# A change to a kernel

A Trainium2 kernel in raw Bass. Each change is traced through the code before it is run; then its result is given, and at the end why.

## The inputs

From the reference program:

~~~python
kernel_name = 'mk_macaron_d1_jaxref_r8_b28879'
_drawn_inputs = setup_inputs
def setup_inputs(seed: int=0):
    np.random.seed(seed)
    _w = jnp.asarray
    def _L0_attn_setup():
        import jax, jax.numpy as jnp
        import numpy as np
        D_MODEL = 256
        D_HEAD = 128
        N_HEADS = 16
        D_LATENT = 64
        B = 2
        S = 256
        key = jax.random.key(seed)
        ks = jax.random.split(key, 6)
        sc = 0.02
        return {'x': jax.random.normal(ks[0], (B, S, D_MODEL), jnp.float32), 'W_down': jax.random.normal(ks[1], (D_LATENT, D_MODEL), jnp.float32) * sc, 'W_uk': jax.random.normal(ks[2], (N_HEADS * D_HEAD, D_LATENT), jnp.float32) * sc, 'W_uv': jax.random.normal(ks[3], (N_HEADS * D_HEAD, D_LATENT), jnp.float32) * sc, 'W_q': jax.random.normal(ks[4], (N_HEADS * D_HEAD, D_MODEL), jnp.float32) * sc, 'W_o': jax.random.normal(ks[5], (D_MODEL, N_HEADS * D_HEAD), jnp.float32) * sc}
    _L0_attn_in = _L0_attn_setup()
    def _L0_ffn_setup():
        import jax, jax.numpy as jnp
        import numpy as np
        import math
        NUM_EXPERTS = 12
        TOP_K = 2
        CAP_FACTOR = 1.25
        key = jax.random.key(seed)
        k0, k1, k2, k3, k4 = jax.random.split(key, 5)
        B, S, H, F = (4, 512, 256, 32)
        hidden_states = jax.random.normal(k0, (B, S, H), jnp.float32)
        gate_w = jax.random.normal(k1, (NUM_EXPERTS, H), jnp.float32) * 0.02
        w1 = jax.random.normal(k2, (NUM_EXPERTS, F, H), jnp.float32) * 0.02
        w2 = jax.random.normal(k3, (NUM_EXPERTS, H, F), jnp.float32) * 0.02
        w3 = jax.random.normal(k4, (NUM_EXPERTS, F, H), jnp.float32) * 0.02
        return dict(hidden_states=hidden_states, gate_w=gate_w, w1=w1, w2=w2, w3=w3)
    _L0_ffn_in = _L0_ffn_setup()
    _d = {'L0_attn_x': _L0_attn_in['x'], 'L0_attn_W_down': _L0_attn_in['W_down'], 'L0_attn_W_uk': _L0_attn_in['W_uk'], 'L0_attn_W_uv': _L0_attn_in['W_uv'], 'L0_attn_W_q': _L0_attn_in['W_q'], 'L0_attn_W_o': _L0_attn_in['W_o'], 'L0_ffn_gate_w': _L0_ffn_in['gate_w'], 'L0_ffn_w1': _L0_ffn_in['w1'], 'L0_ffn_w2': _L0_ffn_in['w2'], 'L0_ffn_w3': _L0_ffn_in['w3']}
    _x0 = _d['L0_attn_x']
    _d['L0_attn_x'] = jax.random.normal(jax.random.fold_in(jax.random.key(seed), 1), (2, 512, 256), dtype=_x0.dtype)
    del _x0
    return _d
def setup_inputs(seed=0):
    import zlib
    import numpy as np
    out = dict(_drawn_inputs(seed))
    spreads = {}
    factors = {'L0_attn_W_down': 7.206,
     'L0_attn_W_uk': 8.0,
     'L0_attn_W_uv': 6.324,
     'L0_attn_W_q': 8.0,
     'L0_attn_W_o': 6.436,
     'L0_ffn_gate_w': 8.0,
     'L0_ffn_w1': 8.0,
     'L0_ffn_w2': 8.0,
     'L0_ffn_w3': 8.0}
    for name, (base, spread) in spreads.items():
        noise = np.random.default_rng([zlib.crc32(name.encode()), seed]).standard_normal(out[name].shape)
        drawn = base * np.exp(spread * noise) if base else spread * noise
        out[name] = jnp.asarray(drawn.astype(out[name].dtype))
    for name, factor in factors.items():
        out[name] = (out[name] * factor).astype(out[name].dtype)
    return out
~~~

## The kernel

This version passes the check below. Parts that the changes do not touch are left out, as marked.

~~~python
import concourse.bass as bass
from concourse import mybir
from contextlib import ExitStack
def bass_macaron_moe_mla_moe(
    nc: bass.Bass,
    x_in: bass.AP,
    W_down: bass.AP,
    W_uk: bass.AP,
    W_uv: bass.AP,
    W_q: bass.AP,
    W_o: bass.AP,
    gate_w: bass.AP,
# ... lines 13 to 16 left out
):
# ... lines 18 to 24 left out
    P = 128
    B, SEQ, D = x_in.shape
    T = B * SEQ
    NB = T // P
    SB = SEQ // P
    DC = D // P
    HALF = T // 2
# ... lines 32 to 36 left out
    CAP = -(-T * 5 // (E * 4))
    LAT = W_down.shape[0]
    H = W_uk.shape[0] // P
    NP = H // 2
    SCALE = 1.0 / float(P) ** 0.5
    EPS = 1e-5
    HUGE = 1.5e38
    HEAD_UNITS = [[(0, 2, 0), (0, 0, 3 * P)], [(0, 3, 0)], [(0, 1, 0), (1, 1, 2 * P)],
                  [(1, 2, 0), (1, 0, 3 * P)], [(1, 3, 0)]]
# ... lines 46 to 53 stand in the diff
    ND, NPE = len(BY_DMA), len(BY_PE)
    PROBS = 5
    OUT_BANK = [2, 0, 1, 7, 3, 2, 5, 4]
    x_d = x_in.rearrange("b s d -> (b s) d").rearrange("(n p) d -> p n d", p=P)
    out_d = out.rearrange("b s d -> (b s) d").rearrange("(n p) d -> p n d", p=P)
    ctx = ExitStack()
    with ctx:
        def sb(name, shape, dt):
            return ctx.enter_context(nc.sbuf_tensor(name, shape, dt))
        def sem(name):
            return ctx.enter_context(nc.semaphore(name))
# ... lines 65 to 72 left out
        X = sb("X", [P, NB, D], F32)
        xn = sb("xn", [P, NB, D], F32)
        xT = sb("xT", [P, DC, HALF], F32)
        xT_hi = sb("xT_hi", [P, DC, T], FP16)
        xT_lo = sb("xT_lo", [P, DC, T], FP16)
        st = sb("st", [P, NB, 6], F32)
        mv = sb("mv", [P, NB, 2], F32)
# ... lines 80 to 86 stand in the diff
        cT_flat = cT[:, :, :, :, :].rearrange("p i a n t -> p (i a n t)")
        taken = [0]
        def within_cT(size, dt):
            at = taken[0]
            taken[0] += size * (2 if dt == F32 else 1)
            assert taken[0] <= NP * 2 * NB * P
            piece = cT_flat[:, at:taken[0]]
            return piece.bitcast(F32) if dt == F32 else piece
        hT_hi = within_cT(FC * T, BF16).rearrange("p (j t) -> p j t", j=FC)
        hT_lo = within_cT(FC * T, BF16).rearrange("p (j t) -> p j t", j=FC)
# ... lines 97 to 108 left out
        wgtT = sb("wgtT", [P, T], BF16)
        w1n = within_cT(FC * D, F32).rearrange("p (j d) -> p j d", j=FC)
        w3n = within_cT(FC * D, F32).rearrange("p (j d) -> p j d", j=FC)
        w2n = within_cT(DC * EF, F32).rearrange("p (c f) -> p c f", c=DC)
        gaten = sb("gaten", [E, D], F32)
        wdn = sb("wdn", [LAT, D], F32)
# ... lines 115 to 117 left out
        w1T = [sb("w1T_hi", [P, DC, EF], BF16), sb("w1T_lo", [P, DC, EF], BF16)]
        w3T = [sb("w3T_hi", [P, DC, EF], BF16), sb("w3T_lo", [P, DC, EF], BF16)]
        w2T = [sb("w2T_hi", [P, FC, D], BF16), sb("w2T_lo", [P, FC, D], BF16)]
        wdT = [sb("wdT_hi", [P, DC, 2, LAT], BF16), sb("wdT_lo", [P, DC, 2, LAT], BF16)]
        wuk = within_cT(H * LAT, F32).rearrange("p (h l) -> p h l", h=H)
        wuv = within_cT(H * LAT, F32).rearrange("p (h l) -> p h l", h=H)
        wqo = sb("wqo", [P, 2, H * D], F32)
# ... lines 125 to 135 stand in the diff
        latT_lo = sb("latT_lo", [P, T], BF16)
        lat = sb("lat", [P, NB, 2 * LAT + 1], BF16)
        stage = sb("stage", [P, 2, T], BF16)
        prob = sb("prob", [P, PROBS, SEQ], F32)
        prob_hl = sb("prob_hl", [P, 2, 2, SEQ], FP16)
        turned = sb("turned", [P, 2, 2, SEQ], FP16)
        pT_hi = sb("pT_hi", [P, 2, SEQ], FP16)
        pT_lo = sb("pT_lo", [P, 2, SEQ], FP16)
        nmax = sb("nmax", [P, UNITS, 2], F32)
        rsum = sb("rsum", [P, B, SB], F32)
        craw = sb("craw", [P, B, SB, LAT], F32)
        cst = sb("cst", [P, B, SB, LAT], F32)
# ... lines 148 to 190 left out
        wuv_lo = sem("wuv_lo")
        n_ps = sem("n_ps")
        n_hi = sem("n_hi")
        n_lo = sem("n_lo")
        lat_ps = sem("lat_ps")
        lat_hi = sem("lat_hi")
        lat_lo = sem("lat_lo")
# ... lines 198 to 204 stand in the diff
        prob_hi = sem("prob_hi")
        prob_lo = sem("prob_lo")
        prob_turned = [sem(f"prob_turned{r}") for r in range(2)]
        turned_used = sem("turned_used")
        pT_ps = sem("pT_ps")
        pThi_ready = sem("pThi_ready")
        pTlo_ready = sem("pTlo_ready")
# ... lines 212 to 219 left out
        cT_early = sem("cT_early")
        cT_mid = sem("cT_mid")
        cT_last = [sem(f"cT_last{b}") for b in range(B)]
# ... lines 223 to 226 left out
        def weight_splits():
            for n, wT in enumerate((w1T, w3T)):
                for c in range(DC):
                    yield bank[2 * n + c][:, 0:EF], [t[:, c, :] for t in wT]
            yield bank[4][:, 0:2 * D], [t[:, 0:2, :].rearrange("p j d -> p (j d)") for t in w2T]
            yield bank[5][:, 0:D], [t[:, 2, :] for t in w2T]
            src = bank[5][:, D:D + DC * LAT].rearrange("p (c l) -> p c l", c=DC)
            yield src.unsqueeze(2).to_broadcast([P, DC, 2, LAT]), [t[:, :, :, :] for t in wdT]
        N_W = 2 * DC + 3
        GATE_AT = D + DC * LAT
        def tokens(t):
            return slice(t * HALF, (t + 1) * HALF)
        def blk(n):
            return slice(n * P, (n + 1) * P)
        def in_order(units, i, j):
            assert j % UNITS in units
            return i * len(units) + (j // UNITS * len(units) + units.index(j % UNITS))
        def beyond(i, j):
            return isinstance(i, int) and i * UNITS + j >= NP * UNITS
        @block.sync
        def _(sp):
            sp.dma_start(X[:, 0:HB // 2, :], x_d[:, 0:HB // 2, :]).then_inc(ld["x0"], 16)
            sp.dma_start(w3n[:, :, :], w3.rearrange("e f d -> (e f) d").rearrange("(j p) d -> p j d", p=P)).then_inc(ld["w3"], 16)
            sp.dma_start(gaten[:, :], gate_w).then_inc(ld["gate"], 16)
            for c in range(DC):
                sp.dma_start(w2n[:, c, :].rearrange("p (e f) -> p e f", e=E),
                             w2[:, blk(c), :].rearrange("e p f -> p e f")).then_inc(ld["w2"], 16)
            sp.dma_start(wdn[:, :], W_down).then_inc(ld["wd"], 16)
            sp.dma_start(wq, W_q.rearrange("(h p) d -> p h d", p=P)).then_inc(ld["wq"], 16)
            sp.dma_start(wuk[:, :, :], W_uk.rearrange("(h p) l -> p h l", p=P)).then_inc(ld["wuk"], 16)
# ... lines 257 to 302 stand in the diff
            sp.wait_ge(stored, 16 * NB)
        @block.gpsimd
        def _(pool):
            nc.gpsimd.memset(onesb[:, :], 1.0).then_inc(ones_ready, 1)
            nc.gpsimd.memset(ident[:, :], 0.0)
            nc.gpsimd.memset(tri[:, :], 1.0)
            nc.gpsimd.memset(maskneg[:, :], 0.0)
            nc.gpsimd.memset(sel[:, :, :], 0.0)
            nc.gpsimd.memset(lat[:, :, LAT:LAT + 1], 1.0)
# ... lines 312 to 330 left out
            def ffn(L):
                for c in range(DC):
                    pool.wait_ge(xT_32[L], c + 1)
                    nc.gpsimd.tensor_tensor(xT_lo[:, c, tokens(0)], xT[:, c, :], xT_hi[:, c, tokens(0)],
# ... lines 335 to 344 left out
                for s in (0, 1, 3):
                    t, j = divmod(s, FC)
                    pool.wait_ge(hThi_ready[L], s + 1)
                    nc.gpsimd.tensor_tensor(hT_lo[:, j, tokens(t)], g[:, j, tokens(t)], hT_hi[:, j, tokens(t)],
# ... lines 349 to 355 left out
            def divide_context(i, side, b):
                of_head = slice(LAT * side, LAT * (side + 1))
                pool.wait_ge(rsum_ready, i * (2 * B) + (side * B + b + 1))
                pool.wait_ge(ctx_free, i * (2 * B) + (side * B + B + b + 1))
                nc.gpsimd.tensor_tensor(cst[:, b, :, :], craw[:, b, :, :],
                                        rsum[:, b, :].unsqueeze(2).to_broadcast([P, SB, LAT]), ALU.mult).then_inc(cst_ready, 1)
                pool.wait_ge(cst_ready, i * (2 * B) + (side * B + b + 1))
                hi, lo = (c[:, bass.ds(i, 1), SB * b:SB * (b + 1), of_head].rearrange("p i n l -> p (i n) l") for c in (c_hi, c_lo))
                nc.gpsimd.tensor_copy(hi, cst[:, b, :, :]).then_inc(chi_ready, 1)
                pool.wait_ge(chi_ready, i * (2 * B) + (side * B + b + 1))
                nc.gpsimd.tensor_tensor(lo, cst[:, b, :, :], hi, ALU.subtract).then_inc(clo_ready, 1)
            def low_part(i, j):
                d = in_order(BY_DMA, i, j)
# ... lines 369 to 375 stand in the diff
                low_part(0, j)
            with pool.Fori(0, NP - 1) as i:
                low_part(i, 8)
                divide_context(i, 0, 0)
                low_part(i, UNITS + 1)
                divide_context(i, 0, 1)
                low_part(i, UNITS + 3)
# ... lines 383 to 385 left out
            low_part(NP - 1, 8)
            for b in range(B):
                divide_context(NP - 1, 0, b)
            ffn(1)
        @block.scalar
        def _(act):
# ... lines 392 to 398 left out
            def split_xT(L, t):
                for c in range(DC):
                    act.wait_ge(xT_ps[2 * L], DC * t + c + 1)
                    nc.scalar.copy(xT_hi[:, c, tokens(t)], bank[6 - 2 * t + c][:, :]).then_inc(xThi_ready[2 * L], 1)
# ... lines 403 to 405 left out
            def ffn(L):
# ... lines 407 to 411 left out
                def silu(s):
                    t, j = divmod(s, FC)
                    act.wait_ge(z_ready[L], s + 1)
                    nc.scalar.activation(g[:, j, tokens(t)], g[:, j, tokens(t)], ACT.Silu).then_inc(silu_ready[L], 1)
                def split_h(s):
                    t, j = divmod(s, FC)
                    act.wait_ge(hw_ready[L], s + 1)
                    nc.scalar.copy(hT_hi[:, j, tokens(t)], g[:, j, tokens(t)]).then_inc(hThi_ready[L], 1)
# ... lines 420 to 441 left out
            for k, (src, dst) in enumerate(weight_splits()):
# ... lines 443 to 456 left out
            for k in range(2 * DC):
                t, c = divmod(k, DC)
                act.wait_ge(xT_ps[1], k + 1)
                nc.scalar.copy(xT_hi[:, c, tokens(t)], bank[k][:, :]).then_inc(xThi_ready[1], 1)
            def split_woT(k):
                act.wait_ge(woT_ps, k + 1)
                nc.scalar.copy(woT[0][:, 2 * k:2 * k + 2, :].rearrange("p h d -> p (h d)"), bank[4 + k % 3][:, :]).then_inc(woT_hi, 1)
            def split_N(k):
                act.wait_ge(n_ps, k + 1)
# ... lines 466 to 472 stand in the diff
                u = j % UNITS
                act.wait_ge(max_ready, i * UNITS + (j + 1))
                if (u - PROBS) % UNITS in BY_DMA and not (isinstance(i, int) and i == 0 and j < PROBS):
                    act.wait_ge(prob_lo, in_order(BY_DMA, i, j - PROBS) + 1)
                for n, (b, q, at) in enumerate(HEAD_UNITS[u % HU]):
                    cols = slice(at, at + P * (q + 1))
                    last = nc.scalar.activation(prob[:, u % PROBS, cols], bank[SCORE_BANK[u]][:, cols], ACT.Exp,
                                                bias=nmax[:, u, n:n + 1])
                last.then_inc(prob_ready, 1)
            def high_part(i, j):
# ... lines 483 to 489 stand in the diff
                r = BY_PE.index(j % UNITS) % 2
                act.wait_ge(pT_ps, n + 1)
                nc.scalar.copy(pT_hi[:, r, :], bank[3 + r][:, :]).then_inc(pThi_ready, 1)
            def attention_step(i, j, queries=True):
                if not beyond(i, j + LEAD - 1):
# ... lines 495 to 502 stand in the diff
                split_woT(k)
            split_queries(0, 0)
            for k in range(3, 8):
                split_woT(k)
            for t in range(2):
                act.wait_ge(lat_ps, t + 1)
                nc.scalar.copy(latT_hi[:, tokens(t)], bank[t][:, :]).then_inc(lat_hi, 1)
            split_queries(0, 1)
            act.wait_ge(lat_ps, 3)
            nc.scalar.copy(lat[:, :, 0:LAT], bank[2][:, :].rearrange("p (n l) -> p n l", n=NB)).then_inc(lat_hi, 1)
            for k in range(4):
                split_N(k)
            for t in range(2):
                split_queries(1, t)
            for j in range(LEAD - 1):
                exponent(0, j)
# ... lines 519 to 532 stand in the diff
                nc.scalar.copy(c_hi[:, NP - 1, SB * b:SB * (b + 1), LAT:2 * LAT], cst[:, b, :, :]).then_inc(chi_last, 1)
            split_last_context(0)
            split_last_context(1)
            layernorm_std(2, 0)
            split_xT(1, 0)
            layernorm_std(2, 1)
            ffn(1)
        @block.vector
        def _(dve):
# ... lines 542 to 570 left out
            def split_xT(L):
                for c in range(DC):
                    dve.wait_ge(xThi_ready[2 * L], DC + c + 1)
                    nc.vector.tensor_tensor(xT_lo[:, c, tokens(1)], bank[4 + c][:, :], xT_hi[:, c, tokens(1)],
                                            ALU.subtract).then_inc(xTlo_ready[2 * L], 1)
            def split_weights(ks):
                for k, (src, dst) in enumerate(weight_splits()):
# ... lines 578 to 590 left out
            def ffn(L):
                def product(s):
                    t, j = divmod(s, FC)
                    dve.wait_ge(h1_ready[L], s + 1)
                    nc.vector.tensor_tensor(g[:, j, tokens(t)], h1c[:, s % 2, :], bank[2 * (s % 2) + 1][:, :],
                                            ALU.mult).then_inc(z_ready[L], 1)
                def weigh(s):
# ... lines 598 to 600 left out
                    nc.vector.tensor_tensor(g[:, j, tokens(t)], g[:, j, tokens(t)], bank[5 + 2 * (s % 2)][:, :],
                                            ALU.mult).then_inc(hw_ready[L], 1)
                def split_h(s):
                    t, j = divmod(s, FC)
                    dve.wait_ge(hThi_ready[L], s + 1)
                    nc.vector.tensor_tensor(hT_lo[:, j, tokens(t)], g[:, j, tokens(t)], hT_hi[:, j, tokens(t)],
# ... lines 607 to 629 left out
                hi, lo = (wgt_hl[:, :, part * 2 * E:(part + 1) * 2 * E].rearrange("p n (s e) -> p s n e", s=2) for part in range(2))
# ... lines 631 to 647 left out
                for n in range(NB):
                    dve.wait_ge(y_ps[L], n + 1)
                    nc.vector.tensor_tensor(X[:, n, :], X[:, n, :], bank[n % 4][:, 0:D], ALU.add).then_inc(x_added[2 * L], 1)
# ... lines 651 to 676 left out
            for k in range(2 * DC):
                t, c = divmod(k, DC)
                dve.wait_ge(xThi_ready[1], k + 1)
                nc.vector.tensor_tensor(xT_lo[:, c, tokens(t)], bank[k][:, :], xT_hi[:, c, tokens(t)],
# ... lines 681 to 689 left out
            def split_queries(i, t):
                dve.wait_ge(u_hi, i * 2 + (t + 1))
                nc.vector.tensor_tensor(stage[:, 1, tokens(t)], bank[7][:, :], stage[:, 0, tokens(t)],
                                        ALU.subtract).then_inc(u_lo, 1)
            def row_max(i, j):
# ... lines 695 to 697 left out
                src = bank[SCORE_BANK[u]]
# ... lines 699 to 701 left out
                else:
                    for n, (b, q, at) in enumerate(parts):
                        last = nc.vector.tensor_reduce(nmax[:, u, n:n + 1], src[:, at:at + P * (q + 1)], AX.X, ALU.max, negate=True)
                last.then_inc(max_ready, 1)
            def split(i, j):
                n = in_order(BY_PE, i, j)
                r = BY_PE.index(j % UNITS) % 2
# ... lines 709 to 711 left out
            def take_context(i, side, b):
                src = bank[5 + b][:, 0:SB * (LAT + 1)].rearrange("p (q l) -> p q l", q=SB)
                dve.wait_ge(clo_ready, i * (2 * B) + (side * B + 1 + b))
                dve.wait_ge(ctx_ps, i * (2 * B) + (side * B + b + 1))
                nc.vector.reciprocal(rsum[:, b, :], src[:, :, LAT]).then_inc(rsum_ready, 1)
                nc.vector.tensor_copy(craw[:, b, :, :], src[:, :, 0:LAT]).then_inc(ctx_free, 1)
            def normalise_last(b):
                src = bank[5 + b][:, 0:SB * (LAT + 1)].rearrange("p (q l) -> p q l", q=SB)
                dve.wait_ge(clo_ready, (H - 1) * B + 1 + b)
                dve.wait_ge(ctx_ps, (H - 1) * B + b + 1)
                nc.vector.reciprocal(rsum[:, b, :], src[:, :, LAT]).then_inc(rsum_ready, 1)
                dve.wait_ge(rsum_ready, (H - 1) * B + b + 1)
                nc.vector.tensor_tensor(cst[:, b, :, :], src[:, :, 0:LAT],
                                        rsum[:, b, :].unsqueeze(2).to_broadcast([P, SB, LAT]), ALU.mult).then_inc(ctx_free, 1)
            def attention_step(i, j, queries=True):
                side, unit = divmod(j - 1, HU)
                if j and unit in LAST_UNIT:
                    take_context(i, side, LAST_UNIT.index(unit))
                if not beyond(i, j + 1) and (j + 1) % UNITS in BY_PE:
# ... lines 731 to 738 stand in the diff
            for k in range(3, 8):
                split_woT(k)
            for t in range(2):
                dve.wait_ge(lat_hi, t + 1)
                nc.vector.tensor_tensor(latT_lo[:, tokens(t)], bank[t][:, :], latT_hi[:, tokens(t)],
                                        ALU.subtract).then_inc(lat_lo, 1)
            split_queries(0, 1)
            dve.wait_ge(lat_hi, 3)
            nc.vector.tensor_tensor(lat[:, :, LAT + 1:2 * LAT + 1], bank[2][:, :].rearrange("p (n l) -> p n l", n=NB),
                                    lat[:, :, 0:LAT], ALU.subtract).then_inc(lat_lo, 1)
            nc.vector.memset(rsum[:, :, :], 0.0).then_inc(ctx_free, B)
            nc.vector.memset(cst[:, :, :, :], 0.0).then_inc(clo_ready, B)
            for k in range(4):
                split_N(k)
            for t in range(2):
                split_queries(1, t)
# ... lines 755 to 767 stand in the diff
                nc.vector.tensor_tensor(lo, cst[:, b, :, :], hi, ALU.subtract).then_inc(clo_last, 1)
            def add_attention(n):
                dve.wait_ge(attn_ps, n + 1)
                nc.vector.tensor_tensor(X[:, n, :], X[:, n, :], bank[OUT_BANK[n]][:, 0:D], ALU.add).then_inc(x_added[1], 1)
            normalise_last(0)
            split(NP - 1, UNITS - 1)
            split_last_context(0)
# ... lines 775 to 788 left out
        def _(pe):
            mm = nc.tensor.matmul
            def split_product(dst, left, right, K, start=True, stop=True):
                terms = [(0, 0, k) for k in range(K)] + [(0, 1, k) for k in range(K)] + [(1, 0, k) for k in range(K)]
                for n, (a, b, k) in enumerate(terms):
# ... lines 794 to 801 left out
            def ffn(L):
                HIDDEN = [(0, n, w, k) for n in range(2) for w in range(2) for k in range(DC)]
                HI = len(HIDDEN)
                HIDDEN += [(1, n, 0, k) for n in range(2) for k in range(DC)]
                def hidden(s, first=0, until=len(HIDDEN)):
                    t, j = divmod(s, FC)
                    for m in range(first, until):
                        part, n, w, k = HIDDEN[m]
# ... lines 810 to 815 left out
                        last = mm(bank[2 * (s % 2) + n][:, :], (w1T, w3T)[n][w][:, k, blk(j)],
                                  (xT_hi, xT_lo)[part][:, k, tokens(t)],
                                  start=(part == 0 and w == 0 and k == 0), stop=(part == 1 and k == DC - 1))
                    if until == len(HIDDEN):
                        last.then_inc(h_ps[L], 1)
                def spread(s):
# ... lines 822 to 824 left out
                    mm(bank[5 + 2 * (s % 2)][:, :], sel[:, j, :], wgtT[:, tokens(t)], start=True, stop=True).then_inc(wexp_ps[L], 1)
# ... lines 826 to 894 left out
                for n in range(NB):
# ... lines 896 to 903 left out
                    for part, wparts in ((0, (0, 1)), (1, (0,))):
                        if part:
                            pe.wait_ge(hTlo_pool[L], (2, 3)[t])
                            pe.wait_ge(hTlo_dve[L], (1, 3)[t])
                        for w in wparts:
                            for k in range(FC):
                                last = mm(bank[n % 4][:, 0:D], (hT_hi, hT_lo)[part][:, k, blk(n)], w2T[w][:, k, :],
                                          start=(part == 0 and w == 0 and k == 0), stop=(part == 1 and k == FC - 1))
# ... lines 912 to 916 left out
            for n, (wn, key) in enumerate(((w1n, "w1"), (w3n, "w3"))):
# ... lines 918 to 924 left out
            for j in range(FC):
                for c in range(DC):
                    at = (j % 2) * D + c * P
# ... lines 928 to 934 left out
            for c in range(DC):
                last = nc.tensor.transpose(bank[5][:, D + c * LAT:D + (c + 1) * LAT], wdn[:, blk(c)], ident[0:LAT, 0:LAT])
# ... lines 937 to 940 left out
            for k in range(4):
                c, hg = divmod(k, 2)
                for h in range(8):
                    last = mm(bank[4 + k][:, LAT * h:LAT * (h + 1)], wq[:, 8 * hg + h, blk(c)], wuk[:, 8 * hg + h, :], start=True, stop=True)
# ... lines 945 to 949 left out
            def transpose_W_o(k):
# ... lines 951 to 953 left out
                    pe.wait_ge(woT_lo, k - 2)
                for h in range(2):
                    for c in range(DC):
                        at = D * h + P * c
                        last = nc.tensor.transpose(bank[4 + k % 3][:, at:at + P], wo[:, c, blk(2 * k + h)], ident[:, :])
                last.then_inc(woT_ps, 1)
            def queries(i, t):
# ... lines 961 to 975 stand in the diff
                    held = HELD_BY[u] + j - u
                    if not (isinstance(i, int) and i * UNITS + held < 0):
                        pe.wait_ge(prob_ready, i * UNITS + (held + 1))
                dst = bank[SCORE_BANK[u]]
                for n, (b, q, at) in enumerate(HEAD_UNITS[u % HU]):
                    cols = slice(at, at + P * (q + 1))
                    keys = slice(SEQ * b, SEQ * b + P * (q + 1))
                    queries_of = uc[:, i * 2 + j // HU, SEQ * b + P * q:SEQ * b + P * (q + 1)]
# ... lines 984 to 987 left out
            def transposes(i, j):
                n = in_order(BY_PE, i, j)
                r = BY_PE.index(j % UNITS) % 2
                pe.wait_ge(prob_ready, i * UNITS + (j + 1))
                if not (isinstance(i, int) and n < 2):
                    pe.wait_ge(pTlo_ready, n - 1)
                for k in range(SB):
                    last = nc.tensor.transpose(bank[3 + r][:, blk(k)], prob[:, j % PROBS, blk(k)], ident[:, :])
                last.then_inc(pT_ps, 1)
            def context(i, j):
                unit, u = j % HU, j % UNITS
                if unit == 0 or unit == 2:
# ... lines 1000 to 1006 stand in the diff
                    parts = [p[:, BY_PE.index(u) % 2, :] for p in (pT_hi, pT_lo)]
                for b, q, at in HEAD_UNITS[unit]:
                    dst = bank[5 + b][:, q * (LAT + 1):(q + 1) * (LAT + 1)]
                    for k in range(q + 1):
                        n = SB * b + k
                        p_hi, p_lo = (p[:, at + P * k:at + P * (k + 1)] for p in parts)
                        mm(dst, p_hi, lat[:, n, 0:LAT + 1], start=(k == 0), stop=False)
                        mm(dst[:, 0:LAT], p_hi, lat[:, n, LAT + 1:2 * LAT + 1], start=False, stop=False)
                        last = mm(dst, p_lo, lat[:, n, 0:LAT + 1], start=False, stop=(k == q))
                if u in BY_DMA:
                    last.then_inc(turned_used, 1)
# ... lines 1018 to 1025 stand in the diff
                if not beyond(i, j + 2) and (j + 2) % UNITS in BY_PE:
                    transposes(i, j + 2)
            for k in range(3):
                transpose_W_o(k)
            pe.wait_ge(m_lo, 4)
            pe.wait_ge(xTlo_ready[1], DC)
            queries(0, 0)
            for k in range(3, 8):
                transpose_W_o(k)
            for t in range(2):
                pe.wait_ge(xTlo_ready[1], DC * (t + 1))
                split_product(bank[t][:, :],
                              lambda k: [w[:, k, :, :].rearrange("p r l -> p (r l)") for w in wdT],
                              lambda k: [xT_hi[:, k, tokens(t)], xT_lo[:, k, tokens(t)]], DC).then_inc(lat_ps, 1)
            queries(0, 1)
            for n in range(NB):
                last = split_product(bank[2][:, LAT * n:LAT * (n + 1)],
# ... lines 1043 to 1046 left out
            for k in range(4):
                pe.wait_ge(woT_lo, (2, 7, 8, 8)[k])
                for h in range(4):
                    side = h % 2
                    last = split_product(bank[3 + k][LAT * side:LAT * (side + 1), D * (h // 2):D * (h // 2 + 1)],
                                         lambda _: [w[:, 4 * k + h, :] for w in wuv_hl],
                                         lambda _: [w[:, 4 * k + h, :] for w in woT], 1)
                last.then_inc(n_ps, 1)
            for t in range(2):
                queries(1, t)
            pe.wait_ge(lat_lo, 3)
            for j in range(LEAD):
                scores(0, j)
# ... lines 1060 to 1071 stand in the diff
                for i in range(first, until):
                    for part, w in TERMS:
                        last = mm(bank[OUT_BANK[n]][:, 0:D], cT[:, i, part, n, :], Nv[w][:, i, :],
# ... lines 1075 to 1086 stand in the diff
            pe.wait_ge(cT_last[1], 16 * 2)
            for n in range(HB, NB):
                if n == NB - 1:
                    transpose_xn(2, 0, 6)
                if n == HB + 1:
                    pe.wait_ge(x_added[1], 1)
                project(n, 0, NP)
# ... lines 1094 to 1098 left out
def kernel(**inputs):
# ... lines 1100 to 1109 left out
    for i, (shape, dtype) in enumerate(_OUTS):
# ... lines 1111 to 1116 left out
~~~

## The check

Each version is built for the chip and then run in the instruction-level simulator with its race detector on. The run must end, and the outputs must be finite and agree with the reference within bounds. A version can fail by a data race, a semaphore race, a deadlock, NaN or inf, wrong values, a read of memory that it has not written, or a refusal by the build. The simulator fills memory that was never written with NaN and refuses most reads of bytes that still belong to an earlier tile.

## Change 1, to the kernel above

~~~diff
--- before.py
+++ after.py
@@ -46,8 +46,8 @@
     HU = len(HEAD_UNITS)
     UNITS = 2 * HU
     LAST_UNIT = [2, 4]
-    SCORE_BANK = [0, 1, 7, 2, 0, 1, 2, 0, 1, 2]
-    HELD_BY = [-3, -2, None, -1, 0, 1, 3, 4, 5, 6]
+    SCORE_BANK = [7, 0, 1, 2, 0, 1, 2, 0, 1, 2]
+    HELD_BY = [None, -3, -2, -1, 1, 2, 3, 4, 5, 6]
     LEAD = 7
     BY_DMA = [1, 3, 6, 8]
     BY_PE = [u for u in range(UNITS) if u not in BY_DMA]
@@ -80,7 +80,8 @@
         ve = sb("ve", [P, NB], F32)
         std = sb("std", [P, NB], F32)
         rstd = sb("rstd", [P, NB], F32)
-        ffn_buf = sb("ffn_buf", [P, 4, T], F32)
+        wide = sb("wide", [P, 2, 4 * T], F32)
+        ffn_buf = wide[:, 0, :].rearrange("p (a n) -> p a n", a=4)
         g = ffn_buf[:, 0:FC, :]
         h1c = ffn_buf[:, FC, :].rearrange("p (b n) -> p b n", b=2)
         cT = sb("cT", [P, NP, 2, NB, P], BF16)
@@ -125,11 +126,11 @@
         wq = wqo[:, 0, :].rearrange("p (h d) -> p h d", h=H)
         wo = wqo[:, 1, :].rearrange("p (c n) -> p c n", c=DC)
         uc = wqo[:, :, :].rearrange("p a n -> p (a n)").bitcast(BF16).rearrange("p (h t) -> p h t", h=H)
-        woT_buf = sb("woT_buf", [P, 2, H * D], BF16)
+        woT_buf = wide[:, 1, :].bitcast(BF16).rearrange("p (a n) -> p a n", a=2)
         woT = [woT_buf[:, part, :].rearrange("p (h d) -> p h d", h=H) for part in range(2)]
-        c_hi = woT_buf[:, :, :].rearrange("p a n -> p (a n)").rearrange("p (i n c) -> p i n c", i=NP, n=NB)
+        c_hl = wide[:, :, :].rearrange("p a n -> p (a n)").bitcast(BF16).rearrange("p (i a n c) -> p i a n c", i=NP, a=2, n=NB)
+        c_hi, c_lo = (c_hl[:, :, part, :, :] for part in range(2))
         wuv_hl = [sb("wuv_hi", [P, H, LAT], BF16), sb("wuv_lo", [P, H, LAT], BF16)]
-        c_lo = ffn_buf[:, :, :].rearrange("p a n -> p (a n)").bitcast(BF16).rearrange("p (i n c) -> p i n c", i=NP, n=NB)
         Mq = [sb("Mq_hi", [P, DC, H, LAT], BF16), sb("Mq_lo", [P, DC, H, LAT], BF16)]
         Nv = [sb("Nv_hi", [P, NP, D], BF16), sb("Nv_lo", [P, NP, D], BF16)]
         latT_hi = sb("latT_hi", [P, T], BF16)
@@ -198,7 +199,7 @@
         u_ps = sem("u_ps")
         u_hi = sem("u_hi")
         u_lo = sem("u_lo")
-        u_moved = [sem(f"u_moved{t}") for t in range(2)]
+        u_moved = sem("u_moved")
         s_ps = sem("s_ps")
         max_ready = sem("max_ready")
         prob_ready = sem("prob_ready")
@@ -257,46 +258,45 @@
             sp.dma_start(wo, W_o.rearrange("(c p) n -> p c n", p=P)).then_inc(ld["wo"], 16)
             sp.dma_start(wuv[:, :, :], W_uv.rearrange("(h p) l -> p h l", p=P)).then_inc(ld["wuv"], 16)
             sp.wait_ge(woT_hi, 8)
-            def transpose_context(i, first, until, done):
-                for part, c in enumerate((c_hi, c_lo)):
-                    sp.dma_start_transpose(cT[:, i, part, first:until, :],
-                                           c[:, i, first:until, :].rearrange("p n c -> p (n c)")).then_inc(done, 16)
-            def move_queries(i, t):
-                sp.wait_ge(u_lo, i * 2 + (t + 1))
+            def transpose_last_context(b):
+                first, until = SB * b, SB * (b + 1)
+                for part in range(2):
+                    sp.dma_start_transpose(cT[:, NP - 1, part, first:until, :],
+                                           c_hl[:, NP - 1, part, first:until, :].rearrange("p n c -> p (n c)")).then_inc(cT_last[b], 16)
+            def move_queries(i):
+                sp.wait_ge(u_lo, i * 2 + 2)
                 for side in range(2):
                     for part in range(2):
-                        sp.dma_start(uc[LAT * part:LAT * (part + 1), i * 2 + side:i * 2 + side + 1, tokens(t)],
-                                     stage[LAT * side:LAT * (side + 1), part:part + 1, tokens(t)]).then_inc(u_moved[t], 16)
+                        sp.dma_start(uc[LAT * part:LAT * (part + 1), i * 2 + side:i * 2 + side + 1, :],
+                                     stage[LAT * side:LAT * (side + 1), part:part + 1, :]).then_inc(u_moved, 16)
             def turn_probabilities(i, j):
                 d = in_order(BY_DMA, i, j)
                 sp.wait_ge(prob_lo, d + 1)
                 if d >= 2:
                     sp.wait_ge(turned_used, d - 1)
-                for part in range(2):
-                    sp.dma_start_transpose(turned[:, d % 2, part, :].rearrange("p (k q) -> p k q", k=SB),
-                                           prob_hl[:, d % 2, part, :]).then_inc(prob_turned[d % 2], 16)
+                sp.dma_start_transpose(turned[:, d % 2, :, :].rearrange("p a (k q) -> p (a k) q", k=SB),
+                                       prob_hl[:, d % 2, :, :].rearrange("p a n -> p (a n)")).then_inc(prob_turned[d % 2], 16)
             for i in range(2):
-                for t in range(2):
-                    move_queries(i, t)
+                move_queries(i)
             for j in BY_DMA[:2]:
                 turn_probabilities(0, j)
             for i in range(NP):
                 turn_probabilities(i, 6)
-                if 0 < i < NP - 1:
-                    move_queries(i + 1, 1)
                 turn_probabilities(i, 8)
                 if i > 0:
                     sp.wait_ge(clo_ready, B + 2 * B * i)
-                    transpose_context(i - 1, 0, NB, cT_mid if i == NP - 1 else cT_early)
+                    sp.dma_start_transpose(cT[:, i - 1, :, :, :].rearrange("p a n t -> p (a n) t"),
+                                           c_hl[:, i - 1, :, :, :].rearrange("p a n c -> p (a n c)")).then_inc(cT_mid if i == NP - 1 else cT_early, 16)
                 if i < NP - 1:
                     turn_probabilities(i + 1, 1)
+                if i < NP - 2:
+                    move_queries(i + 2)
+                if i < NP - 1:
                     turn_probabilities(i + 1, 3)
-                if i < NP - 2:
-                    move_queries(i + 2, 0)
             for b in range(B):
                 sp.wait_ge(clo_ready, B + 2 * B * (NP - 1) + b + 1)
                 sp.wait_ge(clo_last, b + 1)
-                transpose_context(NP - 1, SB * b, SB * (b + 1), cT_last[b])
+                transpose_last_context(b)
             for n in range(NB):
                 sp.wait_ge(x_added[2], n + 1)
                 sp.dma_start(out_d[:, n, :], X[:, n, :]).then_inc(stored, 16)
@@ -369,7 +369,7 @@
                 r = BY_DMA.index(j % UNITS) % 2
                 pool.wait_ge(prob_hi, d + 1)
                 if not (isinstance(i, int) and i == 0 and j in BY_DMA[:2]):
-                    pool.wait_ge(prob_turned[r], i * (16 * ND) + 32 * ((j // UNITS * ND + BY_DMA.index(j % UNITS)) // 2))
+                    pool.wait_ge(prob_turned[r], i * (8 * ND) + 16 * ((j // UNITS * ND + BY_DMA.index(j % UNITS)) // 2))
                 nc.gpsimd.tensor_tensor(prob_hl[:, r, 1, :], prob[:, j % PROBS, :], prob_hl[:, r, 0, :],
                                         ALU.subtract).then_inc(prob_lo, 1)
             for j in (1, 3, 6):
@@ -466,7 +466,7 @@
                 nc.scalar.copy(Nv[0][:, 2 * k:2 * k + 2, :].rearrange("p h d -> p (h d)"), bank[3 + k][:, :]).then_inc(n_hi, 1)
             def split_queries(i, t):
                 if not (isinstance(i, int) and i == 0):
-                    act.wait_ge(u_moved[t], i * 64)
+                    act.wait_ge(u_moved, i * 64)
                 act.wait_ge(u_ps, i * 2 + (t + 1))
                 nc.scalar.copy(stage[:, 0, tokens(t)], bank[7][:, :]).then_inc(u_hi, 1)
             def exponent(i, j):
@@ -483,7 +483,7 @@
                 d = BY_DMA.index(j % UNITS)
                 act.wait_ge(prob_ready, i * UNITS + (j + 1))
                 if not (isinstance(i, int) and i == 0 and j in BY_DMA[:2]):
-                    act.wait_ge(prob_turned[d % 2], i * (16 * ND) + 32 * ((j // UNITS * ND + d) // 2))
+                    act.wait_ge(prob_turned[d % 2], i * (8 * ND) + 16 * ((j // UNITS * ND + d) // 2))
                 nc.scalar.copy(prob_hl[:, d % 2, 0, :], prob[:, j % PROBS, :]).then_inc(prob_hi, 1)
             def split(i, j):
                 n = in_order(BY_PE, i, j)
@@ -495,8 +495,8 @@
                     exponent(i, j + LEAD - 1)
                     if (j + LEAD - 1) % UNITS in BY_DMA:
                         high_part(i, j + LEAD - 1)
-                if queries and j in (8, 10):
-                    split_queries(i + 2, (j - 8) // 2)
+                if queries and j in (5, 7):
+                    split_queries(i + 2, (j - 5) // 2)
                 if not beyond(i, j + 2) and (j + 2) % UNITS in BY_PE:
                     split(i, j + 2)
             for k in range(3):
@@ -519,14 +519,14 @@
                 if j in BY_DMA:
                     high_part(0, j)
             split(0, 0)
-            for j in range(8):
+            for j in range(5):
                 attention_step(0, j)
             with act.Fori(0, NP - 2) as i:
-                for j in range(8, 8 + UNITS):
+                for j in range(5, 5 + UNITS):
                     attention_step(i, j)
-            for j in range(8, 8 + UNITS):
+            for j in range(5, 5 + UNITS):
                 attention_step(NP - 2, j, queries=False)
-            for j in range(8, UNITS):
+            for j in range(5, UNITS - 2):
                 attention_step(NP - 1, j, queries=False)
             def split_last_context(b):
                 act.wait_ge(ctx_free, (H - 1) * B + B + b + 1)
@@ -731,8 +731,8 @@
                     split(i, j + 1)
                 if not beyond(i, j + LEAD):
                     row_max(i, j + LEAD)
-                if queries and j in (8, 10):
-                    split_queries(i + 2, (j - 8) // 2)
+                if queries and j in (5, 7):
+                    split_queries(i + 2, (j - 5) // 2)
             for k in range(3):
                 split_woT(k)
             split_queries(0, 0)
@@ -755,13 +755,15 @@
             for j in range(LEAD):
                 row_max(0, j)
             split(0, 0)
-            for j in range(8):
+            for j in range(5):
                 attention_step(0, j)
             with dve.Fori(0, NP - 2) as i:
-                for j in range(8, 8 + UNITS):
+                for j in range(5, 5 + UNITS):
                     attention_step(i, j)
-            for j in range(8, 8 + UNITS):
+            for j in range(5, 5 + UNITS):
                 attention_step(NP - 2, j, queries=False)
+            for j in range(5, UNITS - 2):
+                attention_step(NP - 1, j, queries=False)
             def split_last_context(b):
                 dve.wait_ge(chi_last, b + 1)
                 hi, lo = (c[:, NP - 1, SB * b:SB * (b + 1), LAT:2 * LAT] for c in (c_hi, c_lo))
@@ -961,15 +963,14 @@
                 if not (isinstance(i, int) and i == 0 and t == 0):
                     pe.wait_ge(u_lo, i * 2 + t)
                 if not isinstance(i, int) and t == 0:
-                    pe.wait_ge(prob_ready, i * UNITS - UNITS + 3)
+                    pe.wait_ge(prob_ready, i * UNITS - UNITS + 1)
                 split_product(bank[7][:, :],
                               lambda k: [m[:, k, bass.ds(i * 2, 2), :].rearrange("p h l -> p (h l)") for m in Mq],
                               lambda k: [xT_hi[:, k, tokens(t)], xT_lo[:, k, tokens(t)]], DC).then_inc(u_ps, 1)
             def scores(i, j):
                 u = j % UNITS
-                first_use = {0: 0, 2: 1}
-                if u in first_use:
-                    pe.wait_ge(u_moved[first_use[u]], i * 64 + 64 * (j // UNITS + 1))
+                if u == 0:
+                    pe.wait_ge(u_moved, i * 64 + 64 * (j // UNITS + 1))
                 if HELD_BY[u] is None:
                     pe.wait_ge(u_lo, 4 if isinstance(i, int) and j < UNITS and i == 0 else i * 2 + (j // UNITS * 2 + 2))
                 else:
@@ -1000,7 +1001,7 @@
                     pe.wait_ge(ctx_free, i * (2 * B) + (j // HU * B + unit // 2 + 1))
                 if u in BY_DMA:
                     d = BY_DMA.index(u)
-                    pe.wait_ge(prob_turned[d % 2], i * (16 * ND) + 32 * ((j // UNITS * ND + d) // 2 + 1))
+                    pe.wait_ge(prob_turned[d % 2], i * (8 * ND) + 16 * ((j // UNITS * ND + d) // 2 + 1))
                     parts = [turned[:, d % 2, part, :] for part in range(2)]
                 else:
                     pe.wait_ge(pTlo_ready, in_order(BY_PE, i, j) + 1)
@@ -1018,8 +1019,8 @@
                 if unit in LAST_UNIT:
                     last.then_inc(ctx_ps, 1)
             def attention_step(i, j, with_queries=True):
-                if with_queries and j in (8, 10):
-                    queries(i + 2, (j - 8) // 2)
+                if with_queries and j in (5, 7):
+                    queries(i + 2, (j - 5) // 2)
                 if not beyond(i, j + LEAD):
                     scores(i, j + LEAD)
                 context(i, j)
@@ -1060,12 +1061,12 @@
                 if j == 2:
                     pe.wait_ge(n_lo, 4)
                     transposes(0, 0)
-            for j in range(8):
+            for j in range(5):
                 attention_step(0, j)
             with pe.Fori(0, NP - 2) as i:
-                for j in range(8, 8 + UNITS):
+                for j in range(5, 5 + UNITS):
                     attention_step(i, j)
-            for j in range(8, 8 + UNITS):
+            for j in range(5, 5 + UNITS):
                 attention_step(NP - 2, j, with_queries=False)
             TERMS = [(0, 0), (0, 1), (1, 0)]
             def project(n, first, until):
@@ -1075,12 +1076,12 @@
                                   start=(i == 0 and (part, w) == TERMS[0]), stop=(i == NP - 1 and (part, w) == TERMS[-1]))
                 if until == NP:
                     last.then_inc(attn_ps, 1)
-            for j in range(8, UNITS):
+            for j in range(5, UNITS):
                 attention_step(NP - 1, j, with_queries=False)
-            pe.wait_ge(cT_early, 16 * 2 * (NP - 2))
+            pe.wait_ge(cT_early, 16 * (NP - 2))
             for n in range(HB):
                 project(n, 0, NP - 2)
-            pe.wait_ge(cT_mid, 16 * 2)
+            pe.wait_ge(cT_mid, 16)
             pe.wait_ge(cT_last[0], 16 * 2)
             for n in range(HB):
                 project(n, NP - 2, NP)
~~~

### Trace

1. Hunks in order.
 - `SCORE_BANK`/`HELD_BY`: unit 0 moves to PSUM bank 7, units 1 to 3 to banks 0, 1, 2.
 - `wide` [P, 2, 4096] F32 replaces `ffn_buf` and `woT_buf`. `c_hl` interleaves the hi and lo parts per pair over all of it.
 - `u_moved` becomes one semaphore.
 - SP: one transpose per probability unit and one per context pair (the last pair excepted). `move_queries(i)` moves both halves and sits between two `turn_probabilities`.
 - Pool, scalar, PE: `prob_turned` counts are halved.
 - Scalar, vector, PE: the query work moves from steps 8/10 to 5/7, and loops cover 5..14 instead of 8..17. Scalar gets `range(5, UNITS - 2)`, vector gets a new loop over the same range for pair NP-1, PE gets `range(5, UNITS)`.
 - PE: the bank 7 wait ends in `+ 1`, `u_moved` is awaited at unit 0 only, and `cT_early`/`cT_mid` counts are halved.

2. Bank table. Bank 0 serves units 1, 4, 7; bank 1 serves 2, 5, 8; bank 2 serves 3, 6, 9. The previous holders are: unit 1 by the prior 7 (-3), 2 by the prior 8 (-2), 3 by the prior 9 (-1), 4 by 1, 5 by 2, 6 by 3, 7 by 4, 8 by 5, 9 by 6. `HELD_BY` agrees in all nine. On first use, banks 0 to 2 held latents, and `pe.wait_ge(lat_lo, 3)` stands before the scores.

3. Does bank 7 alternate safely? Scores of (i+1, unit 0) are issued at step (i, 3). `queries(i + 2, 0)` comes at step 5 and waits `prob_ready` for (i+2)*10-10+1 = 10(i+1)+1, which is the exponent of exactly that unit. The next scores in bank 7, at loop step 13 with argument 20, wait `u_lo` for 2i+6, which is both halves of pair i+2. At the start, unit 0 waits for `u_lo` 4. The bank is guarded both ways.

4. Layout. `wide` takes 32 KiB per partition, as `ffn_buf` and `woT_buf` did together (16 + 16). `c_hl` holds 8*2*8*128 = 16384 bf16, exactly `wide`. Pairs 0..3 lie over `ffn_buf`, 4..7 over `woT_buf`. Context writes come after `n_lo` 4, since `transposes(0, 0)` follows that wait, so `woT` has been read by then. On the far side, `g` of `ffn(1)` overlaps pairs 0..3 only, and PE awaits their transposes through `cT_early` before any projection. The size-1 dim in `c[:, bass.ds(i, 1), ...]` merges without needing a stride match.

5. `u_moved` with one semaphore: can a mixture of two moves meet the wait for 64? Each move is 4 DMAs, 64 in all. The move for pair 1 needs `u_lo` 4, and that needs `split_queries(1, 0)` on scalar, which first waits `u_moved` >= 64. So the first move has landed before the second is issued. For pair p the same line waits p*64. PE at unit 0 of pair i + j//UNITS waits for 64(i + j//UNITS + 1), the full total. It closes.

6. `prob_turned`: each slot gets two units a pair, now 16 each, hence 32 a pair. `8 * ND` = 32. For unit 11 (d = 0 of the next pair) the wait is 32i + 16*(4//2) = 32(i+1), all of pair i in slot 0. For `context` of d = 0, pair 0, it is 16. The values fit. A semaphore at the full multiple means landed data, and the next transpose on a slot needs the scalar/Pool write that waits for the previous one.

7. The merged transposes: `turned[:, d % 2, :, :]` is [P, 2, 512], viewed as 8 blocks of 128, against 1024 input columns. The context form has 16 blocks against 2048 columns. Both are 2-byte, on SP, into SBUF with 128 partitions, which are among the conditions the Trainium skill's page "DMA: Bandwidth & Descriptors" lists for an X-bar transpose. `cT_early`: pairs 0..5 give 6*16 = 96 = `16 * (NP - 2)`. `cT_mid`: pair 6 gives 16. Both totals are met.

8. SP order: iteration i has turn(i,6), turn(i,8), context i-1, turn(i+1,1), `move_queries(i + 2)`, turn(i+1,3). The move needs `u_lo` 2(i+2)+2, produced at step (i, 7). The context that needs turn(i+1,3) is at step (i, 13). Scalar's split at step (i, 5) needs the move of pair i+1, issued in the previous SP iteration. No cycle is visible here.

9. Loop coverage on scalar. The prologue runs steps 0..4, the Fori 5..14 for i = 0..5, then NP-2 runs 5..14 with `queries=False`. The tail runs 5, 6, 7 with `queries=False`: j = 5 gives split 7 and j = 7 gives split 9. `u_hi` increments come from `split_queries` alone: pairs 0 and 1 give 4, the Fori gives 6*2 = 12. The total is 16.

10. Loop coverage on vector. `take_context` runs at j = 3, 5, 8, 10 of each pair but the last, and at j = 3 and 5 of the last. The tail must supply j = 5 of pair NP-1 and split 7 at j = 6. After it, `normalise_last(0)` and `split(NP - 1, UNITS - 1)` follow. The coverage is right, but what does the tail do about queries? The added lines are `for j in range(5, UNITS - 2):` and `attention_step(NP - 1, j)`, with no `queries=False`. The signature is `def attention_step(i, j, queries=True):`, and its last lines are now `if queries and j in (5, 7):` then `split_queries(i + 2, (j - 5) // 2)`.

11. By hand: NP = 8, i = 7, j = 5. `take_context(7, 0, 1)` runs, `split` is skipped because unit 6 is in `BY_DMA`, and `row_max` is skipped because 7*10+12 = 82 >= 80. Then `split_queries(9, 0)` executes `dve.wait_ge(u_hi, i * 2 + (t + 1))` = 19. Step 9 counted 16 increments in all, and scalar and PE both pass False for these steps. Is there a `beyond` guard on this call? There is none. The value 19 is never reached, so the vector queue stops there.

12. Consequence: `split(7, 7)`, `split(7, 9)`, `normalise_last` and everything after are never issued. PE's `context(7, 7)` waits `pTlo_ready` in vain. `clo_last` never reaches its last value, so SP stops too. Nothing resets `u_hi` in the printed lines.

13. PE tail: `range(5, UNITS)` with `with_queries=False` gives contexts 5..9 of pair 7, each once. It adds no fault.

14. Weighing: banks, layout, `u_moved` and `prob_turned` counts hold. The vector tail asks for query work of pair 9, which no other engine produces, on every schedule. The first failure to be expected is a stop with vector waiting on `u_hi` for 19 while it stays at 16.

Verdict before the run: it deadlocks (chance of passing: 3 in 100).

### Result

The version passed the check. It also gave the right result on a Trainium2 chip.

## Why change 1 passed

A near version was refused by the build:

~~~text
AssertionError: Cannot rearrange SBTensorHandle or PSumTensorHandle across different partitions
  line 1111, in kernel: bass_macaron_moe_mla_moe(nc, *args)
  line 246, in bass_macaron_moe_mla_moe: @block.sync
  line 278, in _: move_queries(i, t)
  line 267, in move_queries: sp.dma_start(uc[:, i * 2 + side, tokens(t)].rearrange("(a l) n -> l a n", a=2),
~~~

From that version to this one (the hunks that bear on the fault; 9 others are left out):

~~~diff
--- before.py
+++ after.py
@@ -47,6 +47,6 @@
     UNITS = 2 * HU
     LAST_UNIT = [2, 4]
-    SCORE_BANK = [0, 1, 7, 2, 0, 1, 2, 0, 1, 2]
-    HELD_BY = [-3, -2, None, -1, 0, 1, 3, 4, 5, 6]
+    SCORE_BANK = [7, 0, 1, 2, 0, 1, 2, 0, 1, 2]
+    HELD_BY = [None, -3, -2, -1, 1, 2, 3, 4, 5, 6]
     LEAD = 7
     BY_DMA = [1, 3, 6, 8]
@@ -199,5 +200,5 @@
         u_hi = sem("u_hi")
         u_lo = sem("u_lo")
-        u_moved = [sem(f"u_moved{t}") for t in range(2)]
+        u_moved = sem("u_moved")
         s_ps = sem("s_ps")
         max_ready = sem("max_ready")
@@ -258,13 +259,15 @@
             sp.dma_start(wuv[:, :, :], W_uv.rearrange("(h p) l -> p h l", p=P)).then_inc(ld["wuv"], 16)
             sp.wait_ge(woT_hi, 8)
-            def transpose_context(i, first, until, done):
-                for part, c in enumerate((c_hi, c_lo)):
-                    sp.dma_start_transpose(cT[:, i, part, first:until, :],
-                                           c[:, i, first:until, :].rearrange("p n c -> p (n c)")).then_inc(done, 16)
-            def move_queries(i, t):
-                sp.wait_ge(u_lo, i * 2 + (t + 1))
+            def transpose_last_context(b):
+                first, until = SB * b, SB * (b + 1)
+                for part in range(2):
+                    sp.dma_start_transpose(cT[:, NP - 1, part, first:until, :],
+                                           c_hl[:, NP - 1, part, first:until, :].rearrange("p n c -> p (n c)")).then_inc(cT_last[b], 16)
+            def move_queries(i):
+                sp.wait_ge(u_lo, i * 2 + 2)
                 for side in range(2):
-                    sp.dma_start(uc[:, i * 2 + side, tokens(t)].rearrange("(a l) n -> l a n", a=2),
-                                 stage[LAT * side:LAT * (side + 1), :, tokens(t)]).then_inc(u_moved[t], 16)
+                    for part in range(2):
+                        sp.dma_start(uc[LAT * part:LAT * (part + 1), i * 2 + side:i * 2 + side + 1, :],
+                                     stage[LAT * side:LAT * (side + 1), part:part + 1, :]).then_inc(u_moved, 16)
             def turn_probabilities(i, j):
                 d = in_order(BY_DMA, i, j)
@@ -465,5 +467,5 @@
             def split_queries(i, t):
                 if not (isinstance(i, int) and i == 0):
-                    act.wait_ge(u_moved[t], i * 32)
+                    act.wait_ge(u_moved, i * 64)
                 act.wait_ge(u_ps, i * 2 + (t + 1))
                 nc.scalar.copy(stage[:, 0, tokens(t)], bank[7][:, :]).then_inc(u_hi, 1)
@@ -754,11 +756,13 @@
                 row_max(0, j)
             split(0, 0)
-            for j in range(8):
+            for j in range(5):
                 attention_step(0, j)
             with dve.Fori(0, NP - 2) as i:
-                for j in range(8, 8 + UNITS):
+                for j in range(5, 5 + UNITS):
                     attention_step(i, j)
-            for j in range(8, 8 + UNITS):
+            for j in range(5, 5 + UNITS):
                 attention_step(NP - 2, j, queries=False)
+            for j in range(5, UNITS - 2):
+                attention_step(NP - 1, j, queries=False)
             def split_last_context(b):
                 dve.wait_ge(chi_last, b + 1)
@@ -960,5 +964,5 @@
                     pe.wait_ge(u_lo, i * 2 + t)
                 if not isinstance(i, int) and t == 0:
-                    pe.wait_ge(prob_ready, i * UNITS - UNITS + 3)
+                    pe.wait_ge(prob_ready, i * UNITS - UNITS + 1)
                 split_product(bank[7][:, :],
                               lambda k: [m[:, k, bass.ds(i * 2, 2), :].rearrange("p h l -> p (h l)") for m in Mq],
@@ -966,7 +970,6 @@
             def scores(i, j):
                 u = j % UNITS
-                first_use = {0: 0, 2: 1}
-                if u in first_use:
-                    pe.wait_ge(u_moved[first_use[u]], i * 32 + 32 * (j // UNITS + 1))
+                if u == 0:
+                    pe.wait_ge(u_moved, i * 64 + 64 * (j // UNITS + 1))
                 if HELD_BY[u] is None:
                     pe.wait_ge(u_lo, 4 if isinstance(i, int) and j < UNITS and i == 0 else i * 2 + (j // UNITS * 2 + 2))
~~~

The easiest break is the merged query move. `move_queries(i)` issues four DMAs, for two sides and two parts, each adding 16, so one move is worth 64 on `u_moved`. Scalar's `act.wait_ge(u_moved, i * 64)` and PE's `i * 64 + 64 * (j // UNITS + 1)` both ask for whole moves. Two moves cannot mix in one count. `sp.wait_ge(u_lo, i * 2 + 2)` needs both halves of pair i, and those halves follow scalar's wait for every earlier move.

In the loop, bank 7 is kept between queries and scores by `prob_ready` at `i * UNITS - UNITS + 1`, the exponent of unit 0, its only score tenant, and by unit 0's `u_lo` wait. The vector tail stays out of the query work, because it passes `queries=False`.

The near version was refused at `uc[:, i * 2 + side, tokens(t)].rearrange("(a l) n -> l a n", a=2)`. This splits the partition dim of an SBUF tensor and moves half of it to a later dim. The message forbids rearranging across partitions. The Trainium skill's SBUF page says that partitions come from dim 0 alone. This version slices `LAT * part:LAT * (part + 1)` in dim 0 and issues one DMA per part. A call then issues four DMAs instead of two. It also covers both token halves, so a pair still takes four DMAs, and the one semaphore gains 64 per move instead of 32 on each of two. The four-DMA form already stood in the passing kernel.

The trace in hindsight. Step 10 went wrong. It quotes the added vector line as `attention_step(NP - 1, j)` and says that it has no `queries=False`. The printed line is `attention_step(NP - 1, j, queries=False)`, as in scalar's tail. With False, `if queries and j in (5, 7)` is not taken, `split_queries(9, 0)` is never called, and no wait for 19 exists. Rereading the hunk before following the suspicion would have shown this.

Steps 11 and 12 and the finding in step 14 rest on that misquotation. The arithmetic in them is sound: `u_hi` does end at 16, and a call for pair 9 would hang. The call is simply not there. The passing version therefore has no such fault.

Steps 2, 3, 5 and 6 reach the real guards, with the right numbers. Step 4 is slightly off: `g` takes three of the four slices of `ffn_buf`, which are pairs 0..2, and `h1c` lies over pair 3. The `cT_early` wait covers all four, so its conclusion holds. Step 5 counts 64 per move but does not note that the partition slices in `move_queries` are what make the DMAs legal.

To carry over. When a change moves loop bounds and adds a tail call with an optional flag, reread the added call's arguments in the diff before counting a wait it would reach. When moves share one semaphore, check that each wait asks for whole moves and that no later move in flight can fill its count, and, in raw Bass, that the partition dim of an SBUF operand of a DMA is split by slicing dim 0, not by `rearrange`.
